# A change to a kernel

A Trainium2 kernel in raw Bass. Each change is traced through the code before it is run; then its result is given, and at the end why.

## The inputs

From the reference program:

~~~python
kernel_name = 'mk_seq_postln_d1_jaxref_r8_45a0e1'
~~~

The reference program's inputs, by name, type and shape:

~~~text
L0_attn_x: float32 [2, 1024, 128]
L0_attn_w_qkv: float32 [128, 384]
L0_attn_q_scale: float32 [8]
L0_attn_k_scale: float32 [8]
L0_attn_w_proj: float32 [128, 128]
L0_attn_b_proj: float32 [128]
L0_ffn_w1_w: float32 [512, 128]
L0_ffn_w1_s: float32 [512]
L0_ffn_w2_w: float32 [512, 128]
L0_ffn_w2_s: float32 [512]
L0_ffn_h1_w: float32 [512, 512]
L0_ffn_h1_s: float32 [512]
L0_ffn_h2_w: float32 [512, 512]
L0_ffn_h2_s: float32 [512]
L0_ffn_w3_w: float32 [128, 512]
L0_ffn_w3_s: float32 [128]
~~~

## The kernel

This version passes the check below. Parts that the changes do not touch are left out, as marked.

~~~python
from contextlib import ExitStack
import numpy as np
import concourse.bass as bass
from concourse import mybir
F32 = mybir.dt.float32
F32R = mybir.dt.float32r
BF16 = mybir.dt.bfloat16
I32 = mybir.dt.int32
ALU = mybir.AluOpType
ACT = mybir.ActivationFunctionType
AX = mybir.AxisListType
P = 128
BATCH, SEQ, DIM = 2, 1024, 128
HEADS, HD = 16, 8
TOK = BATCH * SEQ
HID = 512
CH = 512
NCH = TOK // CH
TILES = CH // P
HG = 4
NG = HEADS // HG
KT = SEQ // P
STEPS = NG * KT
BLOCKS = CH // 32
PARTS = 2
QROWS = PARTS * PARTS * HD
MPARTS = 3
HM = HID // P
# ... lines 29 to 35 stand in the diff
C_Q, C_QS, C_K, C_KS = 17, 18, 19, 20
C_QLOW, C_KLOW = 21, 22
NCOL = 23
C_S2H = NCOL
# ... lines 40 to 51 left out
GELU_TILES = (((0,), (1,), (2,), (3,)), ((0, 1), (2, 3)))
ACTS = HM + len(GELU_TILES[0]) + len(GELU_TILES[1])
HELD_STEPS = (2, 14, 18, 19, 20, 22, 25, 29)
SPLIT_SLOTS = ((42, 42, 42, 43), (52, 52, 54, 55))
# ... lines 56 to 78 stand in the diff
            return ctx.enter_context(nc.sbuf_tensor(name, shape, dt))
        def sem(name):
            return ctx.enter_context(nc.semaphore(name))
# ... lines 82 to 84 left out
        xT = sb("xT", [P, TOK], F32)
        xb = sb("xb", [P, NCH * TILES, P], F32)
        wq = sb("wq", [P, 5 * P], F32)
# ... lines 88 to 93 stand in the diff
        ident = sb("ident", [P, P], F32)
        bias_b = sb("bias_b", [P, P], F32)
        wp = sb("wp", [P, P], F32)
        srow = sb("srow", [1, 2 * HD], F32)
# ... lines 98 to 101 left out
        mhalf = sb("mhalf", [P, TILES], F32)
        warm = sb("warm", [P, CH], BF16)
        ones_k = sb("ones_k", [P, P], BF16)
        ka = sb("ka", [P, 2, SEQ], F32R)
# ... lines 106 to 108 left out
        v_all = sb("v_all", [P, BATCH, NG, KT, HG, VW], F32)
# ... lines 110 to 129 left out
        x_lo = sb("x_lo", [P, CH], F32R)
        g_hi = sb("g_hi", [P, HM, CH], F32R)
        g_lo = sb("g_lo", [P, HM, CH], F32R)
# ... lines 133 to 141 stand in the diff
        neg_max, max_res, max_parts = spread[:, 0:MT], spread[:, MT:2 * MT], spread[:, 2 * MT:5 * MT]
        max_padded = spread[:, 2 * MT:2 * MT + P]
        max_row = spread[0:MPARTS * MT, 2 * P:2 * P + P // 2].bitcast(BF16)
# ... lines 145 to 154 stand in the diff
        in_res = sem("in_res")
        in_h1 = sem("in_h1")
        in_h2 = sem("in_h2")
        in_w123 = sem("in_w123")
        consts = sem("consts")
        v_ones = sem("v_ones")
# ... lines 161 to 164 left out
        qk_proj = sem("qk_proj")
        v_proj = sem("v_proj")
        sq_done = sem("sq_done")
        late_sq = sem("late_square_done")
        var_ready = sem("var_ready")
        ln_done = sem("ln_done")
        rinv_done = sem("rinv_done")
        rot_done = sem("rot_done")
        direct = sem("direct_rows_written")
        parts_done = sem("parts_done")
        v_evac = sem("v_evac")
# ... lines 176 to 181 left out
        exp_done = sem("exp_done")
        pv_done = sem("pv_done")
        o_copied = sem("o_copied")
        mix_ready = sem("mix_ready")
        mix_free = sem("mix_free")
# ... lines 187 to 227 left out
        HT = TILES // 2
        HC = CH // 2
        def parts_of(t, at):
            return parts[:, t % 2].rearrange("p a (i q) -> p i a q", i=2)[:, at]
# ... lines 232 to 248 stand in the diff
            sp.dma_start(bias_b[:], bias).then_inc(in_res, 16)
            sp.dma_start(wp[:], w_proj).then_inc(in_res, 16)
            sp.dma_start(xb[:], x_n.rearrange("(t p) c -> p t c", p=P)).then_inc(in_res, 16)
            def stored_rows(k_tiles, q_tiles):
                for t in k_tiles:
                    sp.wait_ge(k_out[t], STORED)
                for t in q_tiles:
                    sp.wait_ge(q_out[t], STORED)
            def load_rows(dst, scr, g, t0, count, signal):
                sp.dma_start(dst.bitcast(F32), strips(scr, g)[:, :, bass.ds(t0, count)]).then_inc(signal, 16)
            def load_group(c, g, shifted=False, values=True, free=True):
                slot = g % 2
                if free:
                    sp.wait_ge(pv_done, (4 * c + g - 1) * KT)
# ... lines 263 to 265 left out
                if shifted:
                    for j in range(HG):
                        sp.dma_start(qm[32 * j:32 * j + MPARTS, slot], m_scr[:, HG * g + j, bass.ds(c * CH, CH)]).then_inc(shift_in[slot], 16)
                if values:
                    vw = KT * HG * VW
                    sp.dma_start(va[:, slot].rearrange("p k h v -> p (k h v)"),
                                 v_all[:].rearrange("p b g k h v -> p (b g k h v)")[:, bass.ds(b * NG * vw + g * vw, vw)]).then_inc(aug_in[slot], 16)
            def maxima(n, c, g):
                sp.wait_ge(max_split, n + 1)
                load_rows(ka[:, 0], k_scr, g, c // 2 * SEQ, SEQ, max_in)
                load_rows(qa[:, 0], q_scr, g, c * CH, CH, max_in)
                sp.wait_ge(max_rows, n + 1)
                for i in range(MPARTS):
                    sp.dma_start(m_scr[i, bass.ds(HG * g, HG), bass.ds(c * CH, CH)],
                                 max_row[i * MT:(i + 1) * MT, :]).then_inc(max_stored, 16)
            sp.wait_ge(bound_flag, 1)
            wide = sp.value_load(flags_i[0:1, 0:1], min_val=0, max_val=1)
            with sp.If(wide == 1):
                stored_rows((0, 1), (0,))
                sp.wait_ge(direct, 7)
# ... lines 286 to 294 stand in the diff
                sp.wait_ge(qk_ready, 2 * STEPS)
                with sp.Fori(1, NCH) as c:
                    with sp.Fori(0, NG) as g:
                        maxima(NG * c + g, c, g)
                sp.wait_ge(max_stored, 16 * MPARTS * NG * NCH)
                sp.wait_ge(v_evac, 4)
                with sp.Fori(1, NCH) as c:
                    for g in range(NG):
                        load_group(c, g, shifted=True)
            with sp.If(wide == 0):
                sp.wait_ge(v_evac, 2)
# ... lines 306 to 313 left out
                sp.wait_ge(v_evac, 4)
# ... lines 315 to 317 left out
            for hf in range(2):
                sp.wait_ge(last_y, hf + 1)
                t0 = (NCH - 1) * TILES + hf * HT
                sp.dma_start(out.rearrange("(t p) c -> p t c", p=P)[:, t0:t0 + HT, :], yo[:, hf * HT:(hf + 1) * HT, :]).then_inc(last_stored, 16)
            sp.wait_ge(last_stored, 32)
        @block.gpsimd
        def _(pool):
            pool.memset(v_all[:], 1.0).then_inc(v_ones, 1)
# ... lines 326 to 328 left out
            def stage(dst, src, blocks, signal):
                pool.dma_start(dst.rearrange("p (k o) -> p k o", k=blocks), src.rearrange("(k p) o -> p k o", p=P)).then_inc(signal, 16)
            def store(n, t, at):
                rows = (k_scr, q_scr)[at][:, t * CH:(t + 1) * CH].rearrange("(r b a) t -> r b a t", b=PARTS, a=PARTS)
                for i in range(PARTS):
                    pool.wait_ge(parts_done, PARTS * n + i + 1)
                    pool.dma_start((rows[:, i, :, :], rows[:, :, i, :])[at],
                                 parts_of(t, at)[:, i:i + 1, :].bitcast(F32).to_broadcast([P, PARTS, CH])).then_inc((k_out, q_out)[at][t], 16)
            pool.wait_ge(qk_proj, 4)
# ... lines 338 to 354 left out
            def finish(c):
# ... lines 356 to 358 left out
                pool.dma_start(out.rearrange("(t p) c -> p t c", p=P)[:, bass.ds(c * TILES, TILES), :], yo).then_inc(stored, 16)
                pool.wait_ge(stored, 16 * (c + 1))
                pool.nop().then_inc(yo_free, 1)
            pool.nop().then_inc(yo_free, 1)
            with pool.Fori(0, NCH - 1) as c:
                finish(c)
            for n in range(4):
                tiles = slice((n % 2) * HT, (n % 2 + 1) * HT)
                pool.wait_ge(last_var, n + 1)
                pool.tensor_tensor(rs[:, tiles], ve[:, tiles], mhalf[:, tiles], ALU.pow).then_inc(last_rstd, 1)
# ... lines 369 to 378 stand in the diff
                return pe.matmul(bank, mean8[:], squares, start=True, stop=True)
            def logits(c, step, pair, shifted):
                g, kt = divmod(step, KT)
                slot = g % 2
                if isinstance(c, int) and g < 2 and not shifted:
                    if pair == 0 and step in DIRECT:
                        pe.wait_ge(direct, DIRECT[step])
                elif kt == 0 and pair == 0:
                    if isinstance(c, int):
                        loads = ROWS_ONLY + LOADED * (g // 2) if shifted else LOADED
                    else:
                        loads = (ROWS_ONLY if shifted else 0) + LOADED * (2 * c + g // 2)
                    pe.wait_ge(aug_in[slot], loads)
# ... lines 392 to 398 stand in the diff
                    if shifted:
                        m_rows = slice(rows.start, rows.start + MPARTS)
                        mm = pe.matmul(s_tile(u)[:, i, :], ones_k[m_rows, :], qm[m_rows, slot, :], start=False, stop=True)
                mm.then_inc(qk_ready, 1)
            def values(c, step):
                g, kt = divmod(step, KT)
                pe.wait_ge(exp_done, 64 * c + 2 * step + 2)
                if kt == 0:
                    wait(pe, o_copied, 4 * c + g)
                for h in range(HG):
                    v = v_all[:, 0, g, kt, h, :] if isinstance(c, int) and c == 0 and g < 2 else va[:, g % 2, kt, h, :]
                    mm = pe.matmul(ps[32 * h:32 * h + VW, O_BANK, :], v, probs[:, step % 4, h, :],
                                   start=(kt == 0), stop=(kt == KT - 1))
                mm.then_inc(pv_done, 1)
            use = [0]
            def mix(base):
                n = use[0]
                use[0] += 1
                wait(pe, mix_free, base + n)
                return ps[:, MIX_BANK, :]
            def project(base, c):
                bank = mix(base)
                pe.wait_ge(attn_turned, c + 1)
                for i in range(TILES):
                    mm = pe.matmul(bank[:, i * P:(i + 1) * P], attnT[:, i * P:(i + 1) * P], wp[:], start=True, stop=True)
                mm.then_inc(mix_ready, 1)
            def x_transpose(base, c):
                bank = mix(base)
                pe.wait_ge(x1_ready, c + 1)
                for i in range(TILES):
                    mm = pe.transpose(bank[:, i * P:(i + 1) * P], x1[:, i, :], ident[:])
                mm.then_inc(mix_ready, 1)
            def w_at(col0):
                return w_hi[:, col0:col0 + P], w_lo[:, col0:col0 + P]
            def up(base, c, i, passes):
                m, w = i // 2, (W1, W2)[i % 2]
                bank = mix(base)
                pe.wait_ge(xs_ready, c + 1)
                todo = [(a, x) for a in w_at(w + m * P)[:1 + (passes > 2)] for x in (x_hi[:], x_lo[:])]
                for j, (a, x) in enumerate(todo):
                    mm = pe.matmul(bank, a, x, start=(j == 0), stop=(j == len(todo) - 1))
                mm.then_inc(mix_ready, 1)
            def from_tiles(bank, c, layer, w_of, first, passes):
                for k in range(HM):
# ... lines 443 to 445 left out
                    for i, (w, x) in enumerate(todo):
                        mm = pe.matmul(bank, w, x, start=(k == 0 and i == 0), stop=(k == HM - 1 and i == len(todo) - 1))
                mm.then_inc(mix_ready, 1)
# ... lines 449 to 452 left out
            def y_transpose(base, c):
                bank = mix(base)
                pe.wait_ge(yT_ready, c + 1)
                for i in range(TILES):
                    mm = pe.transpose(bank[:, i * P:(i + 1) * P], yT[:, i * P:(i + 1) * P], ident[:])
                mm.then_inc(mix_ready, 1)
            def ffn_at(base, c, slot, passes):
# ... lines 460 to 463 left out
                if slot in UP_SLOTS:
                    up(base, c, UP_SLOTS.index(slot), passes)
                for layer in range(2):
                    if slot in HIDDEN_SLOTS[layer]:
                        hidden(base, c, layer, HIDDEN_SLOTS[layer].index(slot), passes)
                if slot == DOWN_SLOT:
                    down(base, c, passes)
                if slot == Y_SLOT:
                    y_transpose(base, c)
            def first_task(n):
# ... lines 474 to 480 stand in the diff
                elif kind == "v":
                    mm = project_v(bank, i)
                elif kind == "var":
                    pe.wait_ge(late_sq, i + 1)
                    mm = variance(bank, late_sets[i % 2][0])
                else:
                    t, of = LATE[i]
                    pe.wait_ge(in_x[t], 16)
                    mm = proj(of + (QS if kind == "swap" else 0), bank, t)
                mm.then_inc(mix_ready, 1)
# ... lines 491 to 502 stand in the diff
                        first_task(TASK_SLOTS.index(2 * step + 1))
                assert use[0] == len(TASKS) == MIX_FIRST
            def keep_warm(count):
                for _ in range(count):
                    pe.matmul(ps[:, MIX_BANK, :], warm[:, 0:P], warm[:], start=True, stop=True)
            def chunk(c, passes, shifted):
                base = MIX_CHUNK * (c - 1) + MIX_FIRST
                use[0], given = 0, 0
                for step in range(STEPS):
                    logits(c, step, 0, shifted)
                    if passes and step in WARM_STEPS:
                        pe.wait_ge(mix_free, base + use[0])
# ... lines 515 to 524 left out
            def last_layer(done, bank0, layer, w_of, tiles, passes):
                for k in range(HM):
                    order = [(m, part) for m in range(tiles) for part in range(2)]
                    if k < HM - 1:
                        order.sort(key=lambda at: at[1])
                    for n, (m, part) in enumerate(order):
# ... lines 531 to 539 left out
                        for i, a in enumerate(w_at(w_of(k, m))[:1 + (passes > 2)]):
                            mm = pe.matmul(ps[:, bank0 + m, :], a, (g_hi, g_lo)[part][:, k, :], start=(k == 0 and part == 0 and i == 0),
                                           stop=(k == HM - 1 and part == 1 and i == (passes > 2)))
                        if k == HM - 1 and part == 1:
                            mm.then_inc(done, 1)
            def last_chunk(passes):
                c = NCH - 1
                def turned(step, bank0, src, after=(0, 0)):
                    for hf in range(2):
                        pe.wait_ge(last_given, step + hf + 1)
                        for i in range(HT):
                            mm = pe.transpose(ps[:, bank0 + hf, i * P:(i + 1) * P], src(hf * HT + i), ident[:])
                        mm.then_inc(last_ready, 1)
                        keep_warm(after[hf])
                pe.wait_ge(mix_free, MIX_CHUNK * (NCH - 1) + MIX_FIRST)
# ... lines 555 to 557 left out
                for hf in range(2):
                    pe.wait_ge(last_given, G_ATTN + hf + 1)
                    for i in range(HT):
                        mm = pe.matmul(ps[:, 4 + hf, i * P:(i + 1) * P], attnT[:, (hf * HT + i) * P:(hf * HT + i + 1) * P], wp[:],
                                       start=True, stop=True)
                    mm.then_inc(last_ready, 1)
# ... lines 564 to 566 left out
                for m in range(HM):
                    for i, w in enumerate((W1, W2)):
                        terms = [(a, x) for a in w_at(w + m * P)[:1 + (passes > 2)] for x in (x_hi[:], x_lo[:])]
                        for j, (a, x) in enumerate(terms):
                            mm = pe.matmul(ps[:, 2 * m + i, :], a, x, start=(j == 0), stop=(j == len(terms) - 1))
                        mm.then_inc(last_up, 1)
# ... lines 573 to 576 left out
            def later_chunks(passes, shifted):
                with pe.Fori(1, NCH) as c:
                    chunk(c, passes, shifted)
                    assert use[0] == MIX_CHUNK
                last_chunk(passes)
# ... lines 582 to 613 stand in the diff
                    h, t = divmod(u, TILES)
                    if u >= 3:
                        pe.wait_ge(max_taken, MT * n + u - 2)
                    rows = slice(32 * h, 32 * h + QROWS)
                    for i in range(2):
                        mm = pe.matmul(s_tile(u)[:, i, :], qa[rows, 0, t * P:(t + 1) * P],
                                       ka[rows, 0, i * CH:(i + 1) * CH], start=True, stop=True)
                    mm.then_inc(max_logits, 1)
                pe.wait_ge(max_split, n + 2)
                pe.transpose(ps[:, MIX_BANK, 0:P], max_padded, ident[:]).then_inc(max_turned, 1)
            with pe.If(wide == 0):
# ... lines 625 to 629 left out
                    later_chunks(2, False)
                with pe.Else():
                    later_chunks(4, False)
# ... lines 633 to 639 stand in the diff
                pe.wait_ge(ones_set, 1)
                first_chunk(True)
                pe.wait_ge(lo_flag, 1)
                pe.wait_ge(exp_done, 2 * STEPS)
                pe.wait_ge(mix_free, MIX_FIRST)
                with pe.Fori(NG, NG * NCH) as n:
                    row_maxima(n)
                pe.wait_ge(max_rows, NG * NCH)
# ... lines 648 to 686 stand in the diff
                    act.wait_ge(parts_done, PARTS * (n + 2))
                nc.scalar.activation(late_sets[n % 2][0], ps[:, MIX_BANK, :], ACT.Square).then_inc(late_sq, 1)
            def late_inverse_root(n):
                at = TASKS.index(("var", n))
                dst = late_sets[n % 2][0]
                act.wait_ge(mix_ready, at + 1)
                nc.scalar.activation(dst, ps[:, MIX_BANK, :], ACT.Ln, bias=eps_c[:]).then_inc(mix_free, 1)
                act.wait_ge(mix_free, at + 1)
                nc.scalar.activation(dst, dst, ACT.Exp, scale=-0.5).then_inc(rinv_done, 1)
            def exp(c, u):
                step, pair = divmod(u, 2)
                act.wait_ge(qk_ready, 64 * c + u + 1)
                if pair == 0:
                    wait(act, pv_done, 32 * c + step - 3)
                nc.scalar.activation(probs[:, step % 4, 2 * pair:2 * pair + 2, :], s_tile(u), ACT.Exp).then_inc(exp_done, 1)
# ... lines 702 to 704 left out
            def gelu(c, layer):
                for i, tiles in enumerate(GELU_TILES[layer]):
                    act.wait_ge(pre_ready, ACTS * c + gelu_count(layer, i))
                    cols = slice(tiles[0] * CH, (tiles[-1] + 1) * CH)
# ... lines 709 to 714 stand in the diff
                    late_inverse_root(RINV_PAIRS.index(u))
            act.preload_act_table_set("exp_and_others")
            with act.Fori(1, NCH) as c:
                for step in range(STEPS):
                    for pair in range(2):
                        exp(c, 2 * step + pair)
                    if step in GATE_STEPS:
                        gate(c - 1, GATE_STEPS.index(step))
                    if step in GELU_STEPS:
                        gelu(c - 1, GELU_STEPS.index(step))
            act.preload_act_table(ACT.Silu)
            for hf in range(2):
                act.wait_ge(last_ready, R_X + hf + 1)
                nc.scalar.copy(x_hi[:, hf * HC:(hf + 1) * HC], ps[:, hf, 0:HC]).then_inc(last_x_high, 1)
            for m in range(HM):
                act.wait_ge(last_up, 2 * m + 1)
                nc.scalar.activation(act_o[:, m * CH:(m + 1) * CH], ps[:, 2 * m, :], ACT.Silu, scale=col[:, C_S1 + m:C_S1 + m + 1]).then_inc(last_act, 1)
            act.preload_act_table(ACT.Gelu)
            for layer in range(2):
                for m in range(HM):
                    act.wait_ge(last_hidden, HM * layer + m + 1)
                    act.wait_ge(last_split, HM * layer + m + 1)
                    nc.scalar.activation(act_o[:, m * CH:(m + 1) * CH], ps[:, HM * layer + m, :], ACT.Gelu,
                                         scale=col[:, (C_H1, C_H2)[layer] + m:(C_H1, C_H2)[layer] + m + 1]).then_inc(last_act, 1)
            act.wait_ge(last_act, 3 * HM)
            for m in range(HM // 2, HM):
                nc.scalar.copy(g_hi[:, m, :], act_o[:, m * CH:(m + 1) * CH]).then_inc(last_high_act, 1)
        @block.vector
        def _(dve):
            links = [0]
            def link(ins, base):
                links[0] += 1
                ins.then_inc(chain, 1)
# ... lines 748 to 751 left out
            dve.wait_ge(in_cols, 16)
            link(nc.vector.tensor_scalar(col[:, C_Q:C_QS + 1], col[:, C_Q:C_QS + 1], HD ** -0.5, None, ALU.mult), 0)
            nc.vector.tensor_scalar(col[:, C_S2H:C_S2H + HM], col[:, C_S2:C_S2 + HM], 0.5, None, ALU.mult)
            dve.wait_ge(in_scales, 16)
            for i in range(2):
                ins = nc.vector.tensor_reduce(flags[:, i:i + 1], srow[:, i * HD:(i + 1) * HD], AX.X, ALU.max, apply_absolute_value=True)
            link(ins, 0)
# ... lines 759 to 770 stand in the diff
                dve.wait_ge(rinv_done, n)
                link(nc.vector.tensor_tensor(h, h, rinv, ALU.mult), 0)
            written = [0]
            def direct_rows(h, lo, n, g, low, dst):
                src = spread[:, 0:n]
                wait(dve, direct, written[0])
                written[0] += 1
                link(nc.vector.stream_shuffle(src, h[:, lo:lo + n], [HD * g + m // 4 for m in range(32)]), 0)
                link(nc.vector.tensor_copy(x_hi[:, 0:n], src), 0)
                nc.vector.scalar_tensor_tensor(out=dst, in0=x_hi[:, 0:n].bitcast(F32), scalar=col[:, low:low + 1], in1=src,
                                               op0=ALU.mult, op1=ALU.add).then_inc(direct, 1)
            def rows_parts(n, t, at, h):
                if t >= 2:
                    dve.wait_ge((k_out, q_out)[at][t - 2], STORED)
                dst = parts_of(t, at)
# ... lines 786 to 818 stand in the diff
                n = use[0]
                use[0] += 1
                dve.wait_ge(mix_ready, base + n + 1)
                return n
            mix_bank = ps[:, MIX_BANK, :]
            def turn_o(c, g):
                dve.wait_ge(pv_done, KT * (4 * c + g + 1))
# ... lines 826 to 838 left out
            def layer_norm(cb, src):
                for i in range(TILES):
                    ins = nc.vector.bn_stats(stats[:, i, :], src[:, i, :])
                link(ins, cb)
                nc.vector.memset(ve[:], 0.0)
                for i in range(TILES):
                    ins = nc.vector.bn_aggr(mv[:, i, :], stats[:, i, :])
                link(ins, cb)
                nc.vector.tensor_scalar(ve[:], mv[:, :, 1], EPS_LN, None, ALU.add).then_inc(var1, 1)
            def scale_rows_of(n, src, dst):
                dve.wait_ge(rstd, n)
                for i in range(TILES):
                    ins = nc.vector.tensor_scalar(dst[:, i, :], src[:, i, :], mv[:, i, 0:1], rs[:, i:i + 1],
# ... lines 852 to 868 left out
            def pre_activation(base, m, c0, signal, gated=False):
                n = mixed(base)
                a, b = (v[:, m * CH:(m + 1) * CH] for v in (pre_a, pre_b))
                if gated:
                    ins = nc.vector.scalar_tensor_tensor(out=b, in0=mix_bank, scalar=col[:, c0 + m:c0 + m + 1], in1=a,
                                                         op0=ALU.mult, op1=ALU.mult)
                else:
                    ins = nc.vector.tensor_scalar(a, mix_bank, col[:, c0 + m:c0 + m + 1], None, ALU.mult)
# ... lines 877 to 927 left out
            def late_products(n):
                h = late_sets[n % 2][1]
                mixed(0)
                t, of = LATE[n]
                dve.wait_ge(late_sq, n + 1)
                turned_by(mix_bank, of, t, h).then_inc(mix_free, 1)
            def late_swap(n):
                t, of = LATE[n]
                k = mixed(0)
                use[0] += 1
                turned_by(mix_bank, of + QS, t, late_sets[n % 2][2]).then_inc(mix_free, 1)
                dve.wait_ge(mix_free, k + 1)
            def late_sum(n):
                h, rot = late_sets[n % 2][1:]
                link(nc.vector.tensor_tensor(h, h, rot, ALU.add), 0)
# ... lines 943 to 949 stand in the diff
                k = mixed(0)
                for i in range(TILES):
                    ins = nc.vector.tensor_copy(v_all[:, t // 2, :, (t % 2) * TILES + i, :, 0:HD],
                                                mix_bank[:, i * P:(i + 1) * P].rearrange("p (g h d) -> p g h d", g=NG, h=HG))
                ins.then_inc(mix_free, 1)
                dve.wait_ge(mix_free, k + 1)
                dve.nop().then_inc(v_evac, 1)
            w_max = stats[:].rearrange("p t s -> p (t s)")
            def split_weights(raw, at, n):
                hi = w_hi[:, at:at + n]
                link(nc.vector.tensor_copy(hi, raw), 0)
                return nc.vector.tensor_tensor(w_lo[:, at:at + n], raw, hi.bitcast(F32), ALU.subtract)
            def largest_low(i, at, n):
                return nc.vector.tensor_reduce(w_max[:, i:i + 1], w_lo[:, at:at + n].bitcast(F32), AX.X, ALU.max, apply_absolute_value=True)
            def turn_group(g):
                turn_o(0, g)
# ... lines 966 to 971 stand in the diff
                turn_group(0)
                late_swap(0)
                dve.wait_ge(in_h1, 16)
# ... lines 975 to 1031 left out
            def row_maxima(n):
                for u in range(MT):
                    dve.wait_ge(max_logits, MT * n + u + 1)
                    ins = nc.vector.tensor_reduce(neg_max[:, u:u + 1], s_tile(u).rearrange("p a q -> p (a q)"), AX.X, ALU.max, negate=True)
# ... lines 1036 to 1066 left out
            def last_norm(hf, a, b):
                tiles = range(hf * HT, (hf + 1) * HT)
                link(nc.vector.tensor_tensor(half_of(r1[:].rearrange("p t c -> p (t c)"), hf), a, b, ALU.add), cb)
                for i in tiles:
                    ins = nc.vector.bn_stats(stats[:, i, :], r1[:, i, :])
                link(ins, cb)
                for i in tiles:
                    ins = nc.vector.bn_aggr(mv[:, i, :], stats[:, i, :])
                link(ins, cb)
                nc.vector.tensor_scalar(ve[:, tiles[0]:tiles[-1] + 1], mv[:, tiles[0]:tiles[-1] + 1, 1], EPS_LN, None, ALU.add).then_inc(last_var, 1)
            def last_scaled(n, hf, dst):
                dve.wait_ge(last_rstd, n + 1)
                for i in range(hf * HT, (hf + 1) * HT):
                    ins = nc.vector.tensor_scalar(dst[:, i, :], r1[:, i, :], mv[:, i, 0:1], rs[:, i:i + 1], ALU.subtract, ALU.mult)
# ... lines 1081 to 1102 left out
            for hf in range(2):
                dve.wait_ge(last_x_high, hf + 1)
                nc.vector.tensor_tensor(half_of(x_lo, hf), ps[:, hf, 0:HC], half_of(x_hi, hf).bitcast(F32), ALU.subtract).then_inc(last_given, 1)
            for m in range(HM):
# ... lines 1107 to 1109 left out
                nc.vector.scalar_tensor_tensor(out=a, in0=ps[:, 2 * m + 1, :], scalar=col[:, C_S2 + m:C_S2 + m + 1],
                                               in1=a, op0=ALU.mult, op1=ALU.mult).then_inc(last_read, 1)
# ... lines 1112 to 1118 left out
            for hf in range(2):
                nc.vector.tensor_scalar(half_of(yT, hf), half_of(ps[:, 0, :], hf), col[:, C_W3:C_W3 + 1], None, ALU.mult).then_inc(last_given, 1)
            for hf in range(2):
                dve.wait_ge(last_ready, R_Y + hf + 1)
                last_norm(hf, ps[:, 1 + hf, 0:HC], half_of(x1.rearrange("p t c -> p (t c)"), hf))
            dve.wait_ge(yo_free, c + 1)
            for hf in range(2):
                last_scaled(2 + hf, hf, yo).then_inc(last_y, 1)
def kernel(**inputs):
# ... lines 1128 to 1131 left out
    swap = (np.arange(DIM) // HD) * HD + (np.arange(DIM) + HD // 2) % HD
    w = a["attn_w_qkv"]
    w_q, w_k, w_v = w[:, :DIM], w[:, DIM:2 * DIM], w[:, 2 * DIM:]
# ... lines 1135 to 1137 left out
    half = HD // 2
    freqs = (np.float32(1.0) / np.float32(1250) ** (np.arange(half, dtype=np.float32) / np.float32(half))).astype(np.float32)
    angle = np.outer(np.arange(SEQ, dtype=np.float32), freqs).astype(np.float32)[:, d_of % half].T
    sign = np.where(d_of < half, -1.0, 1.0).astype(np.float32)[:, None]
    rows_of = np.arange(DIM).reshape(NG, HG, HD).transpose(1, 0, 2).reshape(-1)
    strip_row = np.arange(P)[:, None] % 32
    q_low, k_low = (-(strip_row // n % 2).astype(np.float32) for n in (1, 2))
# ... lines 1145 to 1158 stand in the diff
    sent, args = {}, []
    for name, v in arrays.items():
        v = np.ascontiguousarray(v)
        sent[f"in_{name}"] = v
        args.append(nc.dram_tensor(f"in_{name}", v.shape, mybir.dt.from_np(v.dtype), kind="ExternalInput").ap())
    out = nc.dram_tensor("out_y", (TOK, DIM), F32, kind="ExternalOutput").ap()
    build(nc, *args, out)
    r = run_bass_kernel_spmd(nc, [sent], core_ids=[0])
    return r.results[0]["out_y"].reshape(BATCH, SEQ, DIM)
~~~

## The check

Each version is built for the chip and then run in the instruction-level simulator with its race detector on. The run must end, and the outputs must be finite and agree with the reference within bounds. A version can fail by a data race, a semaphore race, a deadlock, NaN or inf, wrong values, a read of memory that it has not written, or a refusal by the build. The simulator fills memory that was never written with NaN and refuses most reads of bytes that still belong to an earlier tile.

## Change 1, to the kernel above

~~~diff
--- before.py
+++ after.py
@@ -29,7 +29,7 @@
 VW = HD + 1
 EPS_RMS, EPS_LN = 1e-6, 1e-5
 LOGIT_BOUND = 60.0
-MIX_FIRST = 18
+MIX_FIRST = 19
 MIX_CHUNK = 20
 CHAIN_CHUNK = 29
 C_S1, C_S2, C_H1, C_H2, C_W3 = 0, 4, 8, 12, 16
@@ -56,23 +56,36 @@
 X_SLOT, DOWN_SLOT, Y_SLOT = 12, 56, 59
 PROJ_SLOT = 5
 Q, K, QS, KS, V = range(5)
+W_AT = {K: 0, KS: P, Q: 2 * P, QS: 3 * P, V: 4 * P}
 DIRECT = {0: 2, 2: 3, 4: 4, 8: 6, 12: 7}
 LATE = ((1, Q), (2, K), (2, Q), (3, K), (3, Q))
-TASKS = (("proj", 0), ("swap", 0), ("var", 0),
+TASKS = (("v", 1), ("proj", 0), ("swap", 0), ("var", 0),
          ("proj", 1), ("swap", 1), ("var", 1),
          ("proj", 2), ("swap", 2), ("var", 2), ("v", 2),
          ("proj", 3), ("swap", 3), ("var", 3),
          ("proj", 4), ("swap", 4), ("var", 4), ("v", 3), ("flag", 0))
-TASK_SLOTS = (10, 18, 22, 23, 26, 30, 31, 34, 38, 40, 42, 46, 48, 50, 54, 56, 59, 62)
+TASK_SLOTS = (5, 10, 18, 22, 23, 26, 30, 31, 34, 38, 40, 42, 46, 48, 50, 54, 56, 59, 62)
+V_PAIR = 7
 SQUARE_PAIRS = (11, 23, 31, 43, 51)
 RINV_PAIRS = (22, 30, 38, 49, 57)
+def tiles_in_turn(swaps):
+    order, found = [0, 1, 2], []
+    for u in range(2 * STEPS):
+        if u in swaps:
+            order[0], order[1] = order[1], order[0]
+        found.append(order.pop(0))
+        order.append(found[-1])
+    assert found[-3:] == [0, 1, 2]
+    return found
+TILE_SWAPS = (43, 54)
+TILE_OF = tiles_in_turn(TILE_SWAPS)
 def gelu_count(layer, i):
     return HM + sum(len(GELU_TILES[n]) for n in range(layer)) + i + 1
 def wait(eng, sem, count):
     if isinstance(count, int) and count <= 0:
         return
     eng.wait_ge(sem, count)
-def build(nc, x_t, x_n, w_qkv, cols, scale_rows, bias, w_proj, w1, w2, h1, h2, w3, cosines, sines, means, eye, out):
+def build(nc, x_t, x_n, w_qkv, cols, scale_rows, bias, w_proj, w1, w2, h1, h2, w3, tables, means, eye, out):
     ctx = ExitStack()
     with ctx:
         def sb(name, shape, dt):
@@ -88,6 +101,7 @@
         col = sb("col", [P, NCOL + HM], F32)
         rope = sb("rope", [P, 4 * CH], F32)
         cosT, sinT = rope[:, 0:SEQ], rope[:, SEQ:2 * SEQ]
+        rope_t = rope[:].rearrange("p (a t) -> p a t", a=2)
         attnT, yT = rope[:, 0:CH], rope[:, CH:2 * CH]
         x1, yo = (rope[:, i * CH:(i + 1) * CH].rearrange("p (t c) -> p t c", t=TILES) for i in (2, 3))
         mean8 = sb("mean8", [P, P], F32)
@@ -133,9 +147,9 @@
         h1_raw, h2_raw = ffn[:, 0:STAGE], sb("h2_raw", [P, STAGE], F32)
         w_raw = ffn[:, 0:H1 + HM * P]
         prep = probs[:].rearrange("p a h q -> p (a h q)")
-        sq_k, rinv_k, rot_k, sq_q, rinv_q, rot_q, sq_k1 = (prep[:, i * CH:(i + 1) * CH] for i in range(7))
+        sq_k, sq_q, rinv_q, rot_q, sq_k1 = (prep[:, i * CH:(i + 1) * CH] for i in range(5))
         held = [ffn[:, STAGE + i * CH:STAGE + (i + 1) * CH] for i in range(8)]
-        h_k, h_q, h_k1, rinv_k1, rot_k1 = held[0:5]
+        h_k, h_q, h_k1, rinv_k1, rot_k1, rinv_k, rot_k = held[0:7]
         late_sets = (held[5:8], held[2:5])
         MT = HG * TILES
         spread = r1[:].rearrange("p t c -> p (t c)")
@@ -145,10 +159,12 @@
         part16 = spread[:, 3 * P:3 * P + MT // 2].bitcast(BF16)
         ps = ctx.enter_context(nc.psum_tensor("ps", [P, 8, CH], F32))
         O_BANK, MIX_BANK = 6, 7
-        in_w = sem("in_w")
+        in_wk = sem("in_wk")
+        in_wq = sem("in_wq")
         in_wv = sem("in_wv")
+        in_x_first = sem("in_x_first_half")
         in_x = [sem(f"in_x{t}") for t in range(NCH)]
-        in_rope = [sem("in_rope0"), sem("in_rope1")]
+        in_rope = [sem("in_rope0"), sem("in_rope1"), sem("in_rope2")]
         in_cols = sem("in_cols")
         in_means = sem("in_means")
         in_scales = sem("in_scales")
@@ -232,17 +248,20 @@
         def strips(scr, g):
             return scr.rearrange("(j r) t -> j r t", j=HG)[:, bass.ds(HD * PARTS * PARTS * g, HD * PARTS * PARTS)]
         def s_tile(u):
-            return ps[:, 2 * (u % 3):2 * (u % 3) + 2, :]
+            return ps[:, 2 * TILE_OF[u]:2 * TILE_OF[u] + 2, :]
         @block.sync
         def _(sp):
             def load_x(t):
                 sp.dma_start(xT[:, t * CH:(t + 1) * CH], x_t[:, t * CH:(t + 1) * CH]).then_inc(in_x[t], 16)
-            sp.dma_start(wq[:, 0:4 * P], w_qkv[:, 0:4 * P]).then_inc(in_w, 16)
-            sp.dma_start(col[:, 0:NCOL], cols).then_inc(in_cols, 16)
-            sp.dma_start(sinT[:, 0:CH], sines[:, 0:CH]).then_inc(in_rope[0], 16)
+            def load_tables(n, t0, t1):
+                sp.dma_start(rope_t[:, :, t0:t1], tables.rearrange("p (a t) -> p a t", a=2)[:, :, t0:t1]).then_inc(in_rope[n], 16)
+            sp.dma_start(wq[:, 0:2 * P], w_qkv[:, 0:2 * P]).then_inc(in_wk, 16)
+            load_tables(0, 0, HC)
+            sp.dma_start(wq[:, 2 * P:4 * P], w_qkv[:, 2 * P:4 * P]).then_inc(in_wq, 16)
+            load_tables(1, HC, CH)
             load_x(1)
             sp.dma_start(wq[:, 4 * P:5 * P], w_qkv[:, 4 * P:5 * P]).then_inc(in_wv, 16)
-            sp.dma_start(sinT[:, CH:SEQ], sines[:, CH:SEQ]).then_inc(in_rope[1], 16)
+            load_tables(2, CH, SEQ)
             for t in range(2, NCH):
                 load_x(t)
             sp.dma_start(ident[:], eye).then_inc(in_res, 16)
@@ -286,9 +305,9 @@
                 with sp.Fori(0, NG) as g:
                     maxima(g, 0, g)
                 sp.wait_ge(max_stored, 16 * MPARTS * NG)
-                sp.wait_ge(v_evac, 2)
                 for g in range(2):
                     load_group(0, g, shifted=True, values=False, free=False)
+                sp.wait_ge(v_evac, 2)
                 load_group(0, 2, shifted=True)
                 load_group(0, 3, shifted=True)
                 stored_rows((2, 3), (1, 2, 3))
@@ -369,10 +388,12 @@
         @block.tensor
         def _(pe):
             def proj(i, bank, t):
-                return pe.matmul(bank, wq[:, i * P:(i + 1) * P], xT[:, t * CH:(t + 1) * CH], start=True, stop=True)
+                return pe.matmul(bank, wq[:, W_AT[i]:W_AT[i] + P], xT[:, t * CH:(t + 1) * CH], start=True, stop=True)
+            def proj_half(i, bank, hf):
+                return pe.matmul(bank, wq[:, W_AT[i]:W_AT[i] + P], xT[:, hf * HC:(hf + 1) * HC], start=True, stop=True)
             def project_v(bank, t):
                 for i in range(TILES):
-                    mm = pe.matmul(bank[:, i * P:(i + 1) * P], xT[:, t * CH + i * P:t * CH + (i + 1) * P], wq[:, V * P:(V + 1) * P],
+                    mm = pe.matmul(bank[:, i * P:(i + 1) * P], xT[:, t * CH + i * P:t * CH + (i + 1) * P], wq[:, W_AT[V]:W_AT[V] + P],
                                    start=True, stop=True)
                 return mm
             def variance(bank, squares):
@@ -392,7 +413,9 @@
                     if shifted:
                         pe.wait_ge(shift_in[slot], SHIFTED * (2 * c + g // 2 + 1))
                 u = 2 * step + pair
-                wait(pe, exp_done, 64 * c + (u - 2 if u >= 3 else (0, -2, -1)[u]) if u >= 3 or not isinstance(c, int) else 0)
+                before = max(v for v in range(-2 * STEPS, u) if TILE_OF[v % (2 * STEPS)] == TILE_OF[u])
+                if before >= 0 or not isinstance(c, int):
+                    pe.wait_ge(exp_done, 64 * c + before + 1)
                 for i in range(2):
                     rows = slice(32 * (2 * pair + i), 32 * (2 * pair + i) + QROWS)
                     mm = pe.matmul(s_tile(u)[:, i, :], ka[rows, slot, kt * P:(kt + 1) * P], qa[rows, slot, :], start=True, stop=not shifted)
@@ -474,7 +497,7 @@
                 kind, i = TASKS[n]
                 bank = mix(0)
                 if n == 0:
-                    pe.wait_ge(rot_done, 6)
+                    pe.wait_ge(rot_done, 8)
                 if kind == "flag":
                     pe.wait_ge(w_split, 1)
                     mm = pe.matmul(bank[0:1, 0:1], ve[:, 0:1], ones_c[:], start=True, stop=True)
@@ -491,12 +514,16 @@
             def first_chunk(shifted):
                 use[0], given = 0, 0
                 for step in range(STEPS):
+                    if step == 1:
+                        pe.wait_ge(rot_done, 7)
                     logits(0, step, 0, shifted)
                     logits(0, step, 1, shifted)
                     if 2 * step in TASK_SLOTS:
                         first_task(TASK_SLOTS.index(2 * step))
                     if step == 1:
                         pe.wait_ge(o_rows_set, 1)
+                    if step == KT // 2 + 1:
+                        pe.wait_ge(v_evac, 2)
                     if step:
                         values(0, step - 1)
                     if 2 * step + 1 in TASK_SLOTS:
@@ -582,32 +609,38 @@
             pe.wait_ge(warm_set, 1)
             for _ in range(WARM):
                 pe.matmul(ps[:, MIX_BANK, :], warm[:, 0:P], warm[:], start=True, stop=True)
-            pe.wait_ge(in_w, 16)
-            pe.wait_ge(in_x[0], 16)
-            proj(K, ps[:, 0, :], 0).then_inc(qk_proj, 1)
-            proj(KS, ps[:, 1, :], 0).then_inc(qk_proj, 1)
+            pe.wait_ge(in_wk, 16)
+            pe.wait_ge(in_x_first, 16)
+            proj_half(K, ps[:, 0, 0:HC], 0).then_inc(qk_proj, 1)
+            proj_half(KS, ps[:, 1, 0:HC], 0).then_inc(qk_proj, 1)
             pe.wait_ge(in_means, 16)
             pe.wait_ge(sq_done, 1)
-            variance(ps[:, 4, :], sq_k).then_inc(var_ready, 1)
+            variance(ps[:, 5, 0:HC], sq_k[:, 0:HC]).then_inc(var_ready, 1)
+            pe.wait_ge(in_wq, 16)
+            pe.wait_ge(in_x[0], 16)
             proj(Q, ps[:, 2, :], 0).then_inc(qk_proj, 1)
             proj(QS, ps[:, 3, :], 0).then_inc(qk_proj, 1)
             pe.wait_ge(sq_done, 2)
-            variance(ps[:, 5, :], sq_q).then_inc(var_ready, 1)
+            pe.wait_ge(rot_done, 2)
+            variance(ps[:, 0, :], sq_q).then_inc(var_ready, 1)
             pe.wait_ge(in_x[1], 16)
             proj(K, ps[:, MIX_BANK, :], 1).then_inc(qk_proj, 1)
+            proj_half(K, ps[:, 4, 0:HC], 1).then_inc(qk_proj, 1)
+            pe.wait_ge(ln_done, 1)
+            proj_half(KS, ps[:, 5, 0:HC], 1).then_inc(qk_proj, 1)
             proj(KS, ps[:, O_BANK, :], 1).then_inc(qk_proj, 1)
             pe.wait_ge(in_wv, 16)
+            project_v(ps[:, 1, :], 0).then_inc(v_proj, 1)
             pe.wait_ge(ln_done, 2)
-            project_v(ps[:, 5, :], 0).then_inc(v_proj, 1)
             pe.wait_ge(sq_done, 3)
-            variance(ps[:, 4, :], sq_k1).then_inc(var_ready, 1)
-            pe.wait_ge(rot_done, 2)
-            project_v(ps[:, 0, :], 1).then_inc(v_proj, 1)
+            variance(ps[:, 0, :], sq_k1).then_inc(var_ready, 1)
+            pe.wait_ge(v_evac, 1)
+            pe.wait_ge(sq_done, 4)
+            variance(ps[:, 1, 0:HC], sq_k[:, HC:CH]).then_inc(var_ready, 1)
             pe.wait_ge(bound_flag, 1)
             wide = pe.value_load(flags_i[0:1, 0:1], min_val=0, max_val=1)
             pe.wait_ge(rot_done, 4)
-            pe.wait_ge(v_evac, 2)
-            pe.wait_ge(ln_done, 3)
+            pe.wait_ge(ln_done, 4)
             def row_maxima(n):
                 pe.wait_ge(max_in, 16 * 2 * (n + 1))
                 for u in range(MT):
@@ -633,7 +666,8 @@
                 pe.nop()
             with pe.Else():
                 pe.wait_ge(in_res, 64)
-                pe.wait_ge(rot_done, 6)
+                pe.wait_ge(rot_done, 8)
+                pe.wait_ge(ln_done, 4)
                 with pe.Fori(0, NG) as n:
                     row_maxima(n)
                 pe.wait_ge(max_rows, NG)
@@ -648,39 +682,50 @@
                 later_chunks(4, True)
         @block.scalar
         def _(act):
-            act.dma_start(xT[:, 0:CH], x_t[:, 0:CH]).then_inc(in_x[0], 16)
-            act.dma_start(cosT[:, 0:CH], cosines[:, 0:CH]).then_inc(in_rope[0], 16)
+            act.dma_start(xT[:, 0:HC], x_t[:, 0:HC]).then_inc(in_x_first, 16)
+            act.dma_start(col[:, 0:NCOL], cols).then_inc(in_cols, 16)
             act.dma_start(mean8[:], means).then_inc(in_means, 16)
+            act.dma_start(xT[:, HC:CH], x_t[:, HC:CH]).then_inc(in_x[0], 16)
             act.dma_start(srow[:], scale_rows).then_inc(in_scales, 16)
-            act.dma_start(cosT[:, CH:SEQ], cosines[:, CH:SEQ]).then_inc(in_rope[1], 16)
             act.preload_act_table_set("natural_log_exp_and_others")
             act.wait_ge(consts, 1)
             def square(bank, dst):
                 nc.scalar.activation(dst, bank, ACT.Square).then_inc(sq_done, 1)
-            def inverse_root(n, bank, dst):
+            def logarithm(n, bank, dst):
                 act.wait_ge(var_ready, n)
                 nc.scalar.activation(dst, bank, ACT.Ln, bias=eps_c[:]).then_inc(ln_done, 1)
-                act.wait_ge(ln_done, n)
+            def inverse_root(ln, dst):
+                act.wait_ge(ln_done, ln)
                 nc.scalar.activation(dst, dst, ACT.Exp, scale=-0.5).then_inc(rinv_done, 1)
-            def take_v(n, bank):
-                act.wait_ge(v_proj, n)
-                if n == 1:
-                    act.wait_ge(v_ones, 1)
+            def copy_v(t, bank):
                 for i in range(TILES):
-                    ins = nc.scalar.copy(v_all[:, 0, :, (n - 1) * TILES + i, :, 0:HD],
+                    ins = nc.scalar.copy(v_all[:, 0, :, t * TILES + i, :, 0:HD],
                                          bank[:, i * P:(i + 1) * P].rearrange("p (g h d) -> p g h d", g=NG, h=HG))
                 ins.then_inc(v_evac, 1)
             act.wait_ge(qk_proj, 1)
-            square(ps[:, 0, :], sq_k)
-            inverse_root(1, ps[:, 4, :], rinv_k)
+            square(ps[:, 0, 0:HC], sq_k[:, 0:HC])
+            logarithm(1, ps[:, 5, 0:HC], rinv_k[:, 0:HC])
+            inverse_root(1, rinv_k[:, 0:HC])
             act.wait_ge(qk_proj, 3)
             square(ps[:, 2, :], sq_q)
-            inverse_root(2, ps[:, 5, :], rinv_q)
+            logarithm(2, ps[:, 0, :], rinv_q)
+            inverse_root(2, rinv_q)
             act.wait_ge(qk_proj, 5)
             square(ps[:, MIX_BANK, :], sq_k1)
-            take_v(1, ps[:, 5, :])
-            inverse_root(3, ps[:, 4, :], rinv_k1)
-            take_v(2, ps[:, 0, :])
+            act.wait_ge(qk_proj, 6)
+            square(ps[:, 4, 0:HC], sq_k[:, HC:CH])
+            act.wait_ge(v_ones, 1)
+            act.wait_ge(v_proj, 1)
+            copy_v(0, ps[:, 1, :])
+            logarithm(3, ps[:, 0, :], rinv_k1)
+            logarithm(4, ps[:, 1, 0:HC], rinv_k[:, HC:CH])
+            inverse_root(4, rinv_k[:, HC:CH])
+            inverse_root(3, rinv_k1)
+            def late_v(n):
+                act.wait_ge(mix_ready, n + 1)
+                copy_v(1, ps[:, MIX_BANK, :])
+                act.wait_ge(v_evac, 2)
+                act.nop().then_inc(mix_free, 1)
             def late_square(n):
                 act.wait_ge(mix_ready, TASKS.index(("proj", n)) + 1)
                 if n >= 2:
@@ -709,6 +754,8 @@
                     nc.scalar.activation(act_o[:, cols], pre_a[:, cols], ACT.Gelu).then_inc(act_done, 1)
             for u in range(2 * STEPS):
                 exp(0, u)
+                if u == V_PAIR:
+                    late_v(TASKS.index(("v", 1)))
                 if u in SQUARE_PAIRS:
                     late_square(SQUARE_PAIRS.index(u))
                 if u in RINV_PAIRS:
@@ -759,12 +806,16 @@
             link(nc.vector.tensor_scalar(flags[:, 2:3], flags[:, 0:1], flags[:, 1:2], HD ** 0.5, ALU.mult, ALU.mult), 0)
             link(nc.vector.tensor_scalar(flags[:, 3:4], flags[:, 2:3], LOGIT_BOUND, None, ALU.is_gt), 0)
             nc.vector.tensor_copy(flags_i[:, 0:1], flags[:, 3:4]).then_inc(bound_flag, 1)
-            dve.wait_ge(in_rope[0], 32)
+            dve.wait_ge(in_rope[0], 16)
             def turned_by(bank, of, t, dst):
                 table, at = ((cosT, (C_Q, C_K)), (sinT, (C_QS, C_KS)))[of >= QS]
                 half = (t % 2) * CH
                 return nc.vector.scalar_tensor_tensor(out=dst, in0=bank, scalar=col[:, at[of % 2]:at[of % 2] + 1],
                                                       in1=table[:, half:half + CH], op0=ALU.mult, op1=ALU.mult)
+            def turned_half(bank, of, hf, dst):
+                table, at = ((cosT, (C_Q, C_K)), (sinT, (C_QS, C_KS)))[of >= QS]
+                return nc.vector.scalar_tensor_tensor(out=dst, in0=bank, scalar=col[:, at[of % 2]:at[of % 2] + 1],
+                                                      in1=table[:, hf * HC:(hf + 1) * HC], op0=ALU.mult, op1=ALU.mult)
             def rope_of(count, h, rot, rinv, n):
                 dve.wait_ge(rot_done, count)
                 link(nc.vector.tensor_tensor(h, h, rot, ALU.add), 0)
@@ -786,33 +837,38 @@
                 nc.vector.tensor_copy(dst[:, 0, :], h).then_inc(parts_done, 1)
                 dve.wait_ge(parts_done, PARTS * n + 1)
                 nc.vector.tensor_tensor(dst[:, 1, :], h, dst[:, 0, :].bitcast(F32), ALU.subtract).then_inc(parts_done, 1)
+            first, second = slice(0, HC), slice(HC, CH)
             dve.wait_ge(qk_proj, 2)
-            turned_by(ps[:, 1, :], KS, 0, rot_k).then_inc(rot_done, 1)
+            turned_half(ps[:, 1, first], KS, 0, rot_k[:, first]).then_inc(rot_done, 1)
             dve.wait_ge(sq_done, 1)
-            turned_by(ps[:, 0, :], K, 0, h_k).then_inc(rot_done, 1)
-            rope_of(2, h_k, rot_k, rinv_k, 1)
-            direct_rows(h_k, 0, CH // 2, 0, C_KLOW, ka[:, 0, 0:CH // 2])
+            turned_half(ps[:, 0, first], K, 0, h_k[:, first]).then_inc(rot_done, 1)
+            rope_of(2, h_k[:, first], rot_k[:, first], rinv_k[:, first], 1)
+            direct_rows(h_k, 0, HC, 0, C_KLOW, ka[:, 0, first])
+            dve.wait_ge(in_rope[1], 16)
             dve.wait_ge(qk_proj, 4)
             turned_by(ps[:, 3, :], QS, 0, rot_q).then_inc(rot_done, 1)
             dve.wait_ge(sq_done, 2)
             turned_by(ps[:, 2, :], Q, 0, h_q).then_inc(rot_done, 1)
             rope_of(4, h_q, rot_q, rinv_q, 2)
             direct_rows(h_q, 0, CH, 0, C_QLOW, qa[:, 0])
-            direct_rows(h_k, CH // 2, CH // 2, 0, C_KLOW, ka[:, 0, CH // 2:CH])
-            dve.wait_ge(qk_proj, 6)
-            dve.wait_ge(in_rope[1], 32)
+            dve.wait_ge(qk_proj, 8)
+            dve.wait_ge(in_rope[2], 16)
             turned_by(ps[:, O_BANK, :], KS, 1, rot_k1).then_inc(rot_done, 1)
             dve.wait_ge(rot_done, 5)
             nc.vector.memset(ps[:, O_BANK, :], 0.0).then_inc(o_rows_set, 1)
-            dve.wait_ge(sq_done, 3)
+            turned_half(ps[:, 5, first], KS, 1, rot_k[:, second]).then_inc(rot_done, 1)
+            dve.wait_ge(sq_done, 4)
+            turned_half(ps[:, 4, first], K, 1, h_k[:, second]).then_inc(rot_done, 1)
+            rope_of(7, h_k[:, second], rot_k[:, second], rinv_k[:, second], 3)
+            direct_rows(h_k, HC, HC, 0, C_KLOW, ka[:, 0, second])
             turned_by(ps[:, MIX_BANK, :], K, 1, h_k1).then_inc(rot_done, 1)
-            rope_of(6, h_k1, rot_k1, rinv_k1, 3)
+            rope_of(8, h_k1, rot_k1, rinv_k1, 4)
             direct_rows(h_k1, 0, CH, 0, C_KLOW, ka[:, 0, CH:SEQ])
-            rows_parts(0, 0, 0, h_k)
-            rows_parts(1, 0, 1, h_q)
             direct_rows(h_k, 0, CH, 1, C_KLOW, ka[:, 1, 0:CH])
             direct_rows(h_q, 0, CH, 1, C_QLOW, qa[:, 1])
             direct_rows(h_k1, 0, CH, 1, C_KLOW, ka[:, 1, CH:SEQ])
+            rows_parts(0, 0, 0, h_k)
+            rows_parts(1, 0, 1, h_q)
             rows_parts(2, 1, 0, h_k1)
             use = [0]
             def mixed(base):
@@ -943,7 +999,7 @@
             def late_rows(n):
                 a, h = late_sets[n % 2][:2]
                 t, of = LATE[n]
-                dve.wait_ge(rinv_done, 4 + n)
+                dve.wait_ge(rinv_done, 5 + n)
                 link(nc.vector.tensor_tensor(h, h, a, ALU.mult), 0)
                 rows_parts(3 + n, t, 1 - of, h)
             def late_v(t):
@@ -966,6 +1022,7 @@
                 link(normalise(0, g), 0)
             def first_chunk():
                 half = HM * HID // 2
+                use[0] = 1
                 def split_half(raw, at, i):
                     return split_weights(raw[:, i * half:(i + 1) * half], at + i * half, half)
                 late_products(0)
@@ -1145,14 +1202,14 @@
     same_head = np.arange(P)[:, None] // HD == np.arange(P)[None, :] // HD
     arrays = {
         "x_t": x.T, "x_n": x,
-        "w_qkv": np.concatenate([w_q[:, rows_of], w_k[:, rows_of], w_q[:, rows_of[swap]], w_k[:, rows_of[swap]], w_v], axis=1),
+        "w_qkv": np.concatenate([w_k[:, rows_of], w_k[:, rows_of[swap]], w_q[:, rows_of], w_q[:, rows_of[swap]], w_v], axis=1),
         "cols": np.concatenate([by_tile(a["ffn_w1_s"]), by_tile(a["ffn_w2_s"]), by_tile(a["ffn_h1_s"]), by_tile(a["ffn_h2_s"]),
                                 a["ffn_w3_s"][:, None], q_s[:, None], q_s[swap][:, None], k_s[:, None], k_s[swap][:, None], q_low, k_low], axis=1),
         "scale_rows": np.concatenate([a["attn_q_scale"], a["attn_k_scale"]])[None, :],
         "bias": np.broadcast_to(a["attn_b_proj"][None, :], (P, DIM)),
         "w_proj": a["attn_w_proj"][rows_of],
         "w1": a["ffn_w1_w"].T, "w2": a["ffn_w2_w"].T, "h1": a["ffn_h1_w"].T, "h2": a["ffn_h2_w"].T, "w3": a["ffn_w3_w"].T,
-        "cosines": np.cos(angle).astype(np.float32), "sines": (np.sin(angle) * sign).astype(np.float32),
+        "tables": np.concatenate([np.cos(angle).astype(np.float32), (np.sin(angle) * sign).astype(np.float32)], axis=1),
         "means": (same_head / HD).astype(np.float32), "eye": np.eye(P, dtype=np.float32),
     }
     nc = bacc.Bacc("TRN2", target_bir_lowering=False, num_devices=1)
~~~

### Trace

1. Hunks in order.
 - Constants: `MIX_FIRST` 18→19. A ("v", 1) task goes first, at slot 5. `V_PAIR = 7`, `W_AT` and `TILE_OF` are new.
 - Buffers: `rope_t` view. `prep` has five slices. `rinv_k` and `rot_k` move to held[5] and held[6].
 - Semaphores: `in_wk`, `in_wq`, `in_x_first`, a third `in_rope`.
 - `s_tile` follows `TILE_OF`.
 - sync: K weights, Q weights and tables are loaded in pieces; in the wide branch the `v_evac` 2 wait moves below two loads.
 - tensor: `proj_half`, new `exp_done` arithmetic in `logits`, `rot_done` 8 for task 0, `rot_done` 7 at step 1, `v_evac` 2 at step 5, a new prologue over banks 0-7.
 - scalar: half-width square/log, `copy_v`, `late_v`.
 - vector: `turned_half`, new order, `rinv_done` 5+n, `use[0] = 1`.
 - host: weight columns reordered, one `tables` array.

2. Tasks. TASKS has 1+3+3+4+3+5 = 19 entries, TASK_SLOTS has 19, MIX_FIRST is 19. proj 0 is index 1 at slot 10, var 0 index 3 at 22, flag index 18 at 62: each old task keeps its slot. The vector side starts with `use[0] = 1`, so `late_products(0)` waits `mix_ready` 2, which is proj 0. `late_square` and `late_inverse_root` use TASKS.index. The counts agree.

3. Tiles. Round robin to u=42 (tile 0). At 43 the order [1,2,0] becomes [2,1,0]: tile 2, then 44→1, 45→0, 46→2. At 54 the order [0,2,1] becomes [2,0,1]: tile 2, 55→0, 56→1, and so on to 61,62,63 → 0,1,2. The assert holds. u=43 shares its tile with 41 and waits `exp_done` 64c+42; u=54 follows 52 and waits 64c+53. In a later chunk u=0 has before = -3, so 64c-2, the count after exp 61 of the last chunk, the last reader of tile 0. u=1 and u=2 give 64c-1 and 64c. In chunk 0 u<3 skips the wait. `row_maxima` uses u<16, where the tile is still u%3, so its `u - 2` wait stands.

4. Can the tighter wait at 43 or 54 deadlock? In the first chunk exp 52 stands behind `late_square(4)` (after exp 51), needing `mix_ready` 15 from slot 50, emitted in step 25, and `parts_done` 12. Slot 50 needs `mix_free` 14, freed after exp 49. All come before PE reaches step 27; the old u=55 already needed exp 52 with no values between. Exp 41 needs the var 2 task at slot 38. In later chunks the gate and GELU steps are left out.

5. Prologue banks on PE.
 - K half → bank 0, KS half → bank 1, `qk_proj` 1, 2. Square reads bank 0 (`sq_done` 1); vector reads bank 1 (`rot_done` 1), then bank 0 (`rot_done` 2) after `sq_done` 1.
 - Variance 1 → bank 5. Q, QS → banks 2, 3, `qk_proj` 3, 4. Variance 2 → bank 0 after `sq_done` 2 and `rot_done` 2: both readers finished.
 - K t1 → MIX (5); K second half → bank 4, fresh (6); KS second half → bank 5 (7) after `ln_done` 1, its only reader; KS t1 → O_BANK (8).
 - V t0 → bank 1, whose reader ended with `rot_done` 1, below the 2 already awaited.
 - Variance 3 → bank 0 after `ln_done` 2 and `sq_done` 3. Variance 4 → bank 1 after `v_evac` 1 and `sq_done` 4.
 The Trainium skill's PSUM page says two engines on one bank and quadrant collide even on reads. Banks 0, 2, 4 and MIX have both a square and a vector reader; the vector waits `sq_done` 1, 2, 4, 4 respectively, and squares are issued in the order 0, 2, MIX, 4. No pair is left open.

6. Prologue progress. Scalar: square 1, log 1, root 1, square 2, log 2 (var 2 needs `rot_done` 2, which needs only `sq_done` 1), root 2, squares 3 and 4, copy V, logs 3 and 4, root of log 4 (`rinv_done` 3), root of log 3 (`rinv_done` 4). Vector: `rope_of(7, ..., 3)` takes `rinv_k` second half and `rope_of(8, ..., 4)` takes `rinv_k1`: the swapped order matches. `rot_done` 5 is KS t1, 6 KS half, 7 K half, 8 K t1. No cycle. Late roots begin at `rinv_done` 5, matching `5 + n`.

7. First logits. u=0 writes banks 0, 1: `ln_done` 4 covers both logs. u=1 writes banks 2, 3: `rot_done` 4. u=2 writes banks 4, 5: is the second-half projection still being read? `if step == 1: pe.wait_ge(rot_done, 7)` precedes it, with `sq_done` 4 already awaited. The wide branch waits 8.

8. Scratch under `probs`. exp 0 and 1 overwrite `sq_k`, `sq_q`, `rinv_q`, `rot_q`; exp 2 overwrites `sq_k1`. PE read the squares before issuing logits, and the TensorE page has matmuls completing in program order, so `qk_ready` covers them. `rinv_q` and `rot_q` are consumed before direct row set 2, which step 0 awaits; in the wide branch sync waits `direct` 7 before the rows are loaded.

9. held[5] and held[6] are also late_sets[0][0:2]. Could `late_square(0)` overwrite `rinv_k` before the second-half product? It waits `mix_ready` 2; task 0 waits `rot_done` 8, raised by K t1 after `rope_of(7, ...)` and `direct_rows` in vector order. The body of `link` is left out; yet `direct_rows` of the result and the later increment follow on a FIFO engine. held[6] is next written by the vector itself, in `late_products(0)`, behind the same `mix_ready` 2 wait.

10. V t1. Task 0 in step 2 writes MIX: its old readers are covered by `sq_done` 3 and `rot_done` 8. Scalar copies it after exp 7, waits `v_evac` 2, then frees the bank; proj 0 at slot 10 waits `mix_free` 1. values(0, 4) is the first reader of kt=4, in step 5, and `if step == KT // 2 + 1: pe.wait_ge(v_evac, 2)` stands before it. exp 7 needs only logits of step 3, so no cycle. kt 0-3 rest on `v_evac` 1, after `v_ones`. Vector's `late_v` then makes 3 and 4, ordered behind through the mix bank. In the wide branch, groups 0 and 1 load with `values=False`, so the sync wait placed after them neither exposes V nor starves PE.

11. Inputs. `W_AT` K 0, KS 1, Q 2, QS 3, V 4 matches the host concat. `in_wk` and `in_wq` cover the four. The second xT half waits `in_x[0]`, before the first full use. `rope_t` is [P, 2, 1024]; cos fills 0:1024, sin the rest, as `cosT`/`sinT` expect. The vector waits `in_rope[0]` for the first half, [1] before Q, [2] before t1. `DIRECT` counts keep their meaning: k first, q, k second, k1, then three for group 1. `rows_parts` moves later with the same n, so `store` matches.

12. Remaining: three more semaphores, whose total is not printed, and hidden lines using chain counts; nothing printed contradicts them. Riskiest new access is the step-1 logits over banks 4 and 5, closed by `pe.wait_ge(rot_done, 7)`; next is kt=4 of V, closed by the `v_evac` 2 wait. No printed fault was found, so the forecast is that the version passes.

Verdict before the run: it passes the check (chance of passing: 84 in 100).

### Result

The version passed the check. It also gave the right result on a Trainium2 chip.

## Why change 1 passed

A near version failed with a data race:

~~~text
PsumBankConflict: PSUM bank conflict (core 0): DVE READ(ps) and the earlier PE WRITE(ps) both use PSUM bank 0, partitions 0-31, and nothing orders them: the earlier instruction is PE instruction #11 and engine DVE is only synchronized with PE instructions through #10.
Prior Instruction I-595 :  PE Matmult wait:S[sq_done]>=1 out=[dt.float32@ps_set+256:[[4096, 128], [1, 256]]] in=[dt.float32@probs_set:[[8192, 128], [1, 256]], dt.float32@mean8_set:[[128, 128], [1, 128]]] start_tensor_calc=True stop_tensor_calc=True tile_size=(128, 128) tile_position=(0, 0)  update:S[var_ready]++1
[cut]
~~~

From that version to this one (the hunks that bear on the fault; 5 others are left out):

~~~diff
--- before.py
+++ after.py
@@ -617,5 +616,5 @@
             pe.wait_ge(in_means, 16)
             pe.wait_ge(sq_done, 1)
-            variance(ps[:, 0, HC:CH], sq_k[:, 0:HC]).then_inc(var_ready, 1)
+            variance(ps[:, 5, 0:HC], sq_k[:, 0:HC]).then_inc(var_ready, 1)
             pe.wait_ge(in_wq, 16)
             pe.wait_ge(in_x[0], 16)
@@ -623,24 +622,24 @@
             proj(QS, ps[:, 3, :], 0).then_inc(qk_proj, 1)
             pe.wait_ge(sq_done, 2)
-            variance(ps[:, 5, :], sq_q).then_inc(var_ready, 1)
+            pe.wait_ge(rot_done, 2)
+            variance(ps[:, 0, :], sq_q).then_inc(var_ready, 1)
             pe.wait_ge(in_x[1], 16)
             proj(K, ps[:, MIX_BANK, :], 1).then_inc(qk_proj, 1)
             proj_half(K, ps[:, 4, 0:HC], 1).then_inc(qk_proj, 1)
-            proj_half(KS, ps[:, 4, HC:CH], 1).then_inc(qk_proj, 1)
+            pe.wait_ge(ln_done, 1)
+            proj_half(KS, ps[:, 5, 0:HC], 1).then_inc(qk_proj, 1)
             proj(KS, ps[:, O_BANK, :], 1).then_inc(qk_proj, 1)
             pe.wait_ge(in_wv, 16)
-            pe.wait_ge(rot_done, 2)
             project_v(ps[:, 1, :], 0).then_inc(v_proj, 1)
-            pe.wait_ge(ln_done, 1)
+            pe.wait_ge(ln_done, 2)
             pe.wait_ge(sq_done, 3)
             variance(ps[:, 0, :], sq_k1).then_inc(var_ready, 1)
-            pe.wait_ge(ln_done, 2)
+            pe.wait_ge(v_evac, 1)
             pe.wait_ge(sq_done, 4)
-            variance(ps[:, 5, 0:HC], sq_k[:, HC:CH]).then_inc(var_ready, 1)
+            variance(ps[:, 1, 0:HC], sq_k[:, HC:CH]).then_inc(var_ready, 1)
             pe.wait_ge(bound_flag, 1)
             wide = pe.value_load(flags_i[0:1, 0:1], min_val=0, max_val=1)
             pe.wait_ge(rot_done, 4)
-            pe.wait_ge(v_evac, 1)
-            pe.wait_ge(ln_done, 3)
+            pe.wait_ge(ln_done, 4)
             def row_maxima(n):
                 pe.wait_ge(max_in, 16 * 2 * (n + 1))
@@ -706,9 +705,9 @@
             act.wait_ge(qk_proj, 1)
             square(ps[:, 0, 0:HC], sq_k[:, 0:HC])
-            logarithm(1, ps[:, 0, HC:CH], rinv_k[:, 0:HC])
+            logarithm(1, ps[:, 5, 0:HC], rinv_k[:, 0:HC])
             inverse_root(1, rinv_k[:, 0:HC])
             act.wait_ge(qk_proj, 3)
             square(ps[:, 2, :], sq_q)
-            logarithm(2, ps[:, 5, :], rinv_q)
+            logarithm(2, ps[:, 0, :], rinv_q)
             inverse_root(2, rinv_q)
             act.wait_ge(qk_proj, 5)
~~~

The likeliest place to break was bank 0 in the prologue. `proj_half(K, ps[:, 0, 0:HC], 0)` fills it, the scalar engine squares it, and the vector reads it in `turned_half(ps[:, 0, first], K, 0, ...)` after `sq_done` 1.

The near version sent the first variance to `ps[:, 0, HC:CH]`, also after only `sq_done` 1. That count released both the PE write and the vector read. The columns were disjoint, but the bank was the same. The message names the write: PE instruction #11, output at `ps_set+256`, `wait:S[sq_done]>=1`, against a `DVE READ(ps)` of bank 0. The vector read is not named; `turned_half` on bank 0 is the likely one.

This version writes that variance to `ps[:, 5, 0:HC]` and moves `logarithm(1, ...)` there. PE returns to bank 0 only after `pe.wait_ge(rot_done, 2)`, the increment of that vector read. Bank 5 is reused after `ln_done` 1, bank 0 again after `ln_done` 2, and bank 1 again after `v_evac` 1.

The deciding rule is from the Trainium skill's PSUM page: engines must be ordered by bank and quadrant, not by address, and disjoint columns still collide. The message enforces the same rule. The near version's chip behaviour is not run.

The trace in hindsight. The forecast was right. Step 5 decided it: it followed every prologue bank and named `rot_done` 2 and `sq_done` 1 as the guards of bank 0, the place where the near version failed.

Step 6 is false in "which needs only `sq_done` 1": before the increment that makes `rot_done` 2, the vector also waits `in_rope[0]` 16 and `qk_proj` 2, among others. No cycle follows from them.

Step 9 leaned on the left-out part of `link`, and steps 4 and 12 left gate, GELU and semaphore-total lines open. The build and the passing run settle that the semaphores fit and that no deadlock occurred; the chip run gave the right result.

To carry over. When a prologue is split into half-width pieces that share PSUM banks, list every reader of each bank and check that the next PE write waits for all of them, directly or through a reader that itself waited for the others; a disjoint column range, or a wait on only one of two readers when that one has not waited for the other, does not order the bank.
